# A change to a kernel

A Trainium2 kernel in raw Bass. Each change is traced through the code before it is run; then its result is given, and at the end why.

## The inputs

From the reference program:

~~~python
kernel_name = 'mk_gnn_preln_d4_gnn_r32_9c6296'
~~~

The reference program's inputs, by name, type and shape:

~~~text
x: float32 [3125, 128]
src: int32 [50000]
dst: int32 [50000]
edge_attr_16: float32 [50000, 16]
edge_attr_4: float32 [50000, 4]
edge_attr_8: float32 [50000, 8]
node_type_4: int32 [3125]
L1_gnn_W1: float32 [160, 128]
L1_gnn_b1: float32 [128]
L1_gnn_W2: float32 [128, 128]
L1_gnn_b2: float32 [128]
L2_gnn_W_l: float32 [128, 128]
L2_gnn_b_l: float32 [128]
L2_gnn_W_r: float32 [128, 128]
L2_gnn_b_r: float32 [128]
L2_gnn_att: float32 [4, 32]
L2_gnn_bias: float32 [128]
L3_gnn_W_up_s: float32 [32, 32]
L3_gnn_W_up_v: float32 [32, 32]
L3_gnn_W_r1: float32 [8, 8]
L3_gnn_W_r2: float32 [8, 128]
L3_gnn_W_dn_s: float32 [64, 64]
L3_gnn_W_dn_v: float32 [64, 32]
L3_gnn_W_sk_s: float32 [4, 32, 64]
L3_gnn_W_sk_v: float32 [4, 32, 32]
~~~

## The kernel

This version passes the check below. Parts that the changes do not touch are left out, as marked.

~~~python
from contextlib import ExitStack
import concourse.bass as bass
from concourse import mybir
F32 = mybir.dt.float32
BF16 = mybir.dt.bfloat16
I32 = mybir.dt.int32
F32R = mybir.dt.float32r
ALU = mybir.AluOpType
ACT = mybir.ActivationFunctionType
AX = mybir.AxisListType.X
P = 128
NODES, D = 3125, 128
# ... lines 13 to 16 left out
NV = NT + NBLK - 1
VB = 5
NB = NV // VB
DEPTH = 3
SB = 4
NS = -(-NV // SB)
# ... lines 23 to 25 left out
LAST = ((NB - 1) % DEPTH, (NB - 1) // DEPTH)
VG = -(-NV // P)
VW = VG * P
# ... lines 29 to 36 left out
FIRST = 5
# ... lines 38 to 51 left out
SBLK = -(-SLOTS // PER_BLK)
# ... lines 53 to 56 left out
GA = -(-(NVA + 1) // P)
# ... lines 58 to 61 left out
RING = 3
ABLK = NBLK * P
HW = D + 2
SA = 17
GRP = 7
NSRC = 448
LA = GRP * SA
LW = LA
PARTS_L = 2
VPG = P // 8
RG = -(-NV // VPG)
ROWS_RING = 5
GROUPS = ((0, 0, 64), (0, 64, 128), (1, 0, 64), (1, 64, 128), (2, 0, 64), (2, 64, 96), (2, 96, 128), (3, 0, NV - 3 * P))
DSLOT = 64
assert CB * CHUNKS == NBLK
assert GRP * NSRC >= NODES and all((s * 73 + 36) >> 11 == s * SUBW // NSRC for s in range(SUBS))
assert NB * VB == NV and (NB - PEEL) % DEPTH == 0 and AV <= BANKS - 1 and AB * AV < GA * P and SLOTS % 2 == 0 and NVA == NT + SUBS - 1 and SPAN * P <= 4096 and SUBS % PER_BLK == 0 and OBLK == 2 and OVER < P
def gnn_program(nc, x, edge_ids, last_dst, edge_attrs, species, w1a, w1b, b1, w2, row_params, wlr, wup,
                wr1, wr2, wdn_a, wdn_b, wsk, out):
    ctx = ExitStack()
    with ctx:
        def sb(name, shape, dt=F32):
            return ctx.enter_context(nc.sbuf_tensor(name, shape, dt))
        def sem(name):
# ... lines 86 to 91 stand in the diff
        gathered_rows = dram("gathered_rows", [P, NV * D])
        radial_rows = dram("radial_rows", [VG * P, 8 * P])
        radial_hidden = dram("radial_hidden", [VPG * RG * 8, P])
        dst_in_block = dram("dst_in_block", [VG * P * P], mybir.dt.int16)
        block_of_visit = dram("block_of_visit", [VG, P], I32)
        X = sb("X", [P, NBLK, D])
        SIZES = {}
        def place(name, shape, dt=F32):
            SIZES[name] = (sum(SIZES[n][1] for n in SIZES), -(-(shape[1] * shape[2] * shape[3] if len(shape) == 4 else shape[1] * shape[2] if len(shape) == 3 else shape[1]) // 8) * 8)
            return sb(name, shape, dt)
        ALL_W = 44208
        with nc.sbuf_tensor("ALL_R", [P, ALL_W], F32R) as ALL_R:
            pass
        HB = place("HB", [P, NBLK * HW])
        H = HB[:, 0:NBLK * D].rearrange("p (b d) -> p b d", b=NBLK)
        HT_AT = NV * 8 + NPAD + 136
        RX = place("RX", [P, HT_AT + 2 * NV * HEADS + 80])
        HT = (RX, HT_AT)
        with nc.sbuf_tensor("HOT_R", [P, 2 * VB * NSRC], F32R) as HOT_R:
            pass
        SCR = place("SCR", [P, 7688])
        AT = place("AT", [P, ROWS, NV + 1])
        EI = place("EI", [P, 5, VW])
        with nc.sbuf_tensor("GROUPED_GAP", [P, DEPTH * VB * (D + P) - 4 * VB * LA - 4], F32):
            with nc.sbuf_tensor("GROUPED_R", [P, 4 * VB * LA], F32R) as GROUPED_R:
# ... lines 117 to 126 left out
        src_idx = sb("src_idx", [P, NV + 1], I32)
        block_words = sb("block_words", [1, NB], I32)
# ... lines 129 to 132 left out
        iota_h = sb("iota_h", [P, NSRC + P], mybir.dt.int16)
# ... lines 134 to 136 left out
        bv = sb("bv", [P, GA])
# ... lines 138 to 160 left out
        def view(t, offset, dims, parts=P, dt=None):
            t, at = t if isinstance(t, tuple) else (t, 0)
            width = 1
            for n in t.shape[1:]:
                width *= n
            return bass.AP(t, offset + at, [[width, parts]] + [list(d) for d in dims])
        def adj(slot):
            return lambda c, m: exact((RX, slot * ABLK + c * m), [[1, m]])
        def first_adj(b):
            at = b % RING * P if b < NBLK else (RING + b - NBLK) * P
            return lambda c, m: exact((RX, c * WIDE + at), [[1, m]])
        H0 = view(HB, 0, [[HW, NBLK], [1, HW]])
        HIGH0_AT = 2 * VB * NSRC
        PART1_AT = SH * (NV + 1)
        IN_AT = (ROWS * (NV + 1) - PART1_AT) // D - NBLK
        assert HIGH0_AT + NPAD <= 7680 and (NBLK - IN_AT) * D + OBLK * 2 * HW <= 4 * NT + 600
        def high(p, c):
            return (AT, PART1_AT + c * D) if p else (SCR, HIGH0_AT + c * D)
# ... lines 179 to 184 left out
        def sel_tile(m):
            return EI, m % SEL_RING * P
        def exact(at, dims, parts=P):
            tensor, offset = at
            name = [n for n, u in (("HB", HB), ("RX", RX), ("SCR", SCR), ("AT", AT), ("EI", EI), ("G", G), ("begins", begins)) if u is tensor][0]
            return bass.AP(ALL_R, SIZES[name][0] + offset, [[ALL_W, parts]] + [list(d) for d in dims])
# ... lines 191 to 198 left out
        WORD_AT = RING * ABLK
# ... lines 200 to 206 left out
        WIDE = (RING * PER_BLK + OVER) * SUBW
        KEY_AT = 22 * (NV + 1)
        assert NBLK * WIDE <= SIZES["RX"][1] + NPAD + 1280 and ROWS * (NV + 1) - KEY_AT >= 16 * KEYS // 2
        assert all((m * 171 >> 12) == m // (RING * PER_BLK) for m in range(SUBS))
        def wide(at, n):
            return exact((RX, 0), [[WIDE, NBLK], [1, 64 * SUBW]])[:, :, bass.ds(at, n)]
# ... lines 213 to 225 left out
        holds, used = [None] * RING, [-1] * RING
        for i in range(LAYERS):
            nodes = list(range(NBLK)) if i % 2 else list(range(NBLK - 1, -1, -1))
            for b in list(range(NBLK, SBLK)) + nodes:
                n = len(STEPS)
                fetch, last = 0, -1
                if n < FIRST:
                    STEPS.append((i, b, None, 0, -1))
                    continue
                if b not in holds:
                    r = min(range(RING), key=lambda q: used[q])
                    last, holds[r] = max(used[r], FIRST - 1), b
                    fetch = sum(st[2] == r and st[3] > 0 for st in STEPS) + 1
                slot = holds.index(b)
                used[slot] = n
                STEPS.append((i, b, slot, fetch, last))
        N_STEP = len(STEPS)
        ROWS_OF = [P if b < SBLK - 1 else SLOTS * SUBW - b * P for b in range(SBLK)]
        stored = lambda r: len(range(r, SBLK, RING))
        SPREAD = FULL - FIRST
        BATCH_OF = [list(range(NB * (n - FIRST) // SPREAD, NB * (n + 1 - FIRST) // SPREAD)) if FIRST <= n < FULL else [] for n in range(N_STEP)]
        assert sum(BATCH_OF, []) == list(range(NB))
# ... lines 248 to 258 left out
        assert 2 * NSRC + LA <= 1280
        attr_rows = view(SCR, 0, [[N_ATTR * P, 2], [1, N_ATTR * P]])
        def id_rows(g):
            return view(HT, g * 3 * P, [[1, 3 * P]]).bitcast(I32)
        attr_fills = lambda groups: [(g, j) for g in groups for j in range(2, 7)]
        FILLS = attr_fills(range(2)) + [(g, j) for g in range(VG) for j in range(2)] + attr_fills(range(2, VG))
        KINDS_AT, KINDS_END, N_FILL = 10, 10 + 2 * VG, 7 * VG
        LAST_ATTRS = N_FILL - 5
        def of_kind(f):
            return KINDS_AT <= f < KINDS_END
        def nth(f):
            return f - KINDS_AT if of_kind(f) else f if f < KINDS_AT else f - 2 * VG
        def fill_bank(f):
            return nth(f) % 4 + (0 if of_kind(f) else 4)
        def key_bank(g):
            return g % 4
        def fill_copy(f):
            g, j = FILLS[f]
            n = 1 if j == 1 else 4
            if j < 2:
                w = P
                dst = view(EI, 4 * j * VW + g * P, [[VW, n], [1, w]])
            else:
                w = min(P, NV + 1 - g * P)
# ... lines 283 to 288 stand in the diff
        PARTS3_AT = OHD_AT + 2 * VB * P // 2
        HIGH_AT = PARTS3_AT + 2 * VB * 24
        LOW_AT = HIGH_AT + VB * SA
        LEFT_AT = LOW_AT + VB * SA
        GROUP_AT = LEFT_AT + VB * 16
        GROUPED_AT = GROUP_AT + VB * GRP
        assert GROUPED_AT <= DEPTH * VB * (D + P) - 4 * VB * LA
        def grouped(p, j):
            return GROUPED_R[:, (2 * p + j) * VB * LA:(2 * p + j + 1) * VB * LA]
        def OHD(p):
            return view(G, OHD_AT + p * VB * P // 2, [[1, VB * P // 2]]).bitcast(BF16).rearrange("p (v n) -> p v n", v=VB)
        def attr_parts(p):
            return view(G, PARTS3_AT + p * VB * 24, [[1, VB * 24]]).bitcast(BF16).rearrange("p (v n) -> p v n", v=VB)
        Z_AT = 0
        ROWS_AT = 2 * VB * D
        RADIAL_AT = ROWS_AT + (ROWS_RING - DEPTH) * VB * D
        NEAR_AT = 5888
        assert RADIAL_AT + RG * P <= 7680 and NEAR_AT + DEPTH * VB * P // 2 <= SH * (NV + 1)
        def score_rows(i):
            return view(G, i * VB * D, [[D, SB], [1, D]]) if i < DEPTH else view(SCR, ROWS_AT + (i - DEPTH) * VB * D, [[D, SB], [1, D]])
        def near(i):
            return view(AT, NEAR_AT + i * VB * P // 2, [[1, SB * P // 2]]).bitcast(mybir.dt.int16)
# ... lines 311 to 315 left out
        assert RB_AT + BACK * SB * D <= ROWS * (NV + 1)
# ... lines 317 to 330 left out
        SIZE = [min(SB, NV - SB * j) for j in range(NS)]
        GROUP_OF = [max(i for i in range(len(GROUPS)) if STARTS[i] <= SB * j) for j in range(NS)]
        FIRST_SUM = [GROUP_OF.index(i) for i in range(len(GROUPS))]
        RATED = [-(-(g * P + p1) // SB) for g, p0, p1 in GROUPS]
        assert all(v % SB == 0 for v in STARTS)
# ... lines 336 to 347 left out
        def rows_of(t, first, n, offset, dims):
# ... lines 349 to 352 left out
            return bass.AP(t, first * width + offset + at, [[width, n]] + [list(d) for d in dims])
        def back_rows(j):
            return AT, RB_AT + j % BACK * SB * D
        PAD = 96
        assert 2 * SB * PAD <= NBLK * 32 and DENS + 8 * (NBLK - 1) + PAD <= Z_PS
        def padded(j):
            return means, j % 2 * SB * PAD
        def OHS(j):
            return view(AT, SPECIES_AT + NPAD + SPECIES * OUTW + j % DEPTH * SB * P, [[P, SB], [1, P]])
# ... lines 362 to 376 left out
        assert SKIP_STEP * (NBLK + 1) < NB - DEPTH
# ... lines 378 to 383 left out
        S = {}
        def s(name):
            if name not in S:
                S[name] = sem(name)
            return S[name]
        block = ctx.enter_context(nc.Block())
        def batches(eng, body):
            for k in range(NB):
                body(k, k % DEPTH, k // DEPTH)
        uses = lambda p: (NB - 1 - p) // DEPTH + 1
# ... lines 394 to 410 left out
        def _(sp):
# ... lines 412 to 418 left out
            sp.dma_start(rowi[:, 2 * NT:2 * NT + VW], block_of_visit.rearrange("g v -> (g v)").rearrange("(o n) -> o n", o=1)).then_inc(s("blocks_in"), 16)
            def store_radial_rows(g):
                sp.wait_ge(s(f"attrs_in{g % 2}"), 16 * (g // 2 + 1))
                sp.dma_start(radial_rows[g * P:(g + 1) * P, :], view(SCR, (g % 2) * N_ATTR * P + 20 * P, [[1, 8 * P]])).then_inc(s(f"radial_rows_stored{g % 2}"), 16)
# ... lines 423 to 433 left out
            for b in range(SBLK):
                copied = sp.value_load(store_words[0:1, b:b + 1], min_val=PER_BLK // 2, max_val=SLOTS // 2) if b < NBLK else SLOTS // 2
                sp.wait_ge(s("pair_copied"), copied)
                at = b % RING * P if b < NBLK else (RING + b - NBLK) * P
                m = ROWS_OF[b]
                sp.dma_start(adjacency[b][:, 0:NBLK * m].rearrange("p (c n) -> p c n", c=NBLK), wide(at, m).bitcast(F32)).then_inc(s(f"block_moved{b % RING}"), 16)
            for r in range(RING):
                sp.wait_ge(s(f"block_moved{r}"), 16 * stored(r))
            sp.wait_ge(s("vectors_moved"), 16)
            for n, (i, b, slot, fetch, last) in enumerate(STEPS):
                if n == 2 * SBLK + RING + 1:
                    sp.wait_ge(s("block_updated"), 2 * NBLK)
                    sp.dma_start(view(AT, (SH + 1) * (NV + 1), [[1, 3 * (NV + 1)]]), vector_rows).then_inc(s("vectors_moved"), 16)
                if fetch:
                    sp.wait_ge(s("block_summed"), last + 1)
                    m = NBLK * ROWS_OF[b]
                    sp.dma_start(exact((RX, slot * ABLK), [[1, m]]).bitcast(F32), adjacency[b][:, 0:m]).then_inc(s(f"block_moved{slot}"), 16)
            SP_HIDDEN = RG // 2 + DEPTH + 2
            def load_rows(j):
                v, w = SB * j, SIZE[j] * D
                sp.wait_ge(s(f"rows_stored{j % ROWS_RING}"), 16 * (j // ROWS_RING + 1))
# ... lines 455 to 457 left out
            sp.wait_ge(s("attrs_summed"), NB)
            sp.dma_start(view(AT, SPECIES_AT + NPAD + SPECIES * OUTW, [[1, VW]], 1).bitcast(I32),
                         block_of_visit.rearrange("g v -> (g v)").rearrange("(o n) -> o n", o=1)).then_inc(s("blocks_in"), 16)
            for i in range(2):
                src = XL
                for c in range(CHUNKS):
                    sp.wait_ge(s("table_ready"), CHUNKS * i + c + 1)
                    sp.dma_start(tables[i][c * CB * P:(c + 1) * CB * P, :].rearrange("(b p) d -> p b d", p=P),
                                 src[:, c * CB:(c + 1) * CB]).then_inc(s("table_written"), 16)
                if i == 0:
                    sp.wait_ge(s("attrs_summed"), NB)
                    sp.dma_start(view(AT, SPECIES_AT, [[1, NPAD]]).bitcast(I32), species.partition_broadcast(P)).then_inc(s("species_loaded"), 16)
                    sp.dma_start(view(AT, SKIP_AT, [[1, SPECIES * OUTW]]), wsk).then_inc(s("species_loaded"), 16)
                    sp.dma_start(radial, radial_rows.rearrange("v (a e) -> (v a) e", e=P)[0:RG * P, :].rearrange("(g p) e -> p g e", p=P)).then_inc(s("radial_loaded"), 16)
                    sp.wait_ge(s("radial_zeroed"), 1)
                    for j in range(VPG):
                        sp.dma_start(wr1_s[8 * j:8 * j + 8, 8 * j:8 * j + 8], wr1.rearrange("(a q) c -> a q c", q=VB)[:, 0, 0:8]).then_inc(s("radial_loaded"), 16)
                    for k in range(NS + DEPTH):
                        if k < NS:
                            if k >= DEPTH:
                                sp.wait_ge(s("z_hot"), k - DEPTH + 1)
                            w = SIZE[k] * P
                            sp.dma_start(near(k % DEPTH)[:, 0:w], dst_in_block[k * SB * P:k * SB * P + w].partition_broadcast(P)).then_inc(s(f"near_in{k % DEPTH}"), 16)
# ... lines 481 to 487 stand in the diff
                        if k == SP_HIDDEN:
                            sp.wait_ge(s("radial_hidden_ready"), RG // 2)
                            sp.dma_start(radial_hidden.rearrange("(g p) e -> p g e", p=P), radial).then_inc(s("hidden_stored"), 16)
                    for k in range(NS + 2, N_STEPS):
                        for j in sums_at(k):
                            load_rows(j)
                    for i in range(ROWS_RING):
                        sp.wait_ge(s(f"rows_stored{i}"), 16 * len(range(i, NS, ROWS_RING)))
                    sp.wait_ge(s("hidden_stored"), 16)
                if i == 1:
                    def load_hidden(k, p, m):
                        if late(k, DEPTH):
                            sp.wait_ge(s("conv_weights_made"), k - DEPTH + 1)
                        sp.dma_start(bc(SCR, CH_AT + p * P, [[1, P]], 8 * VB),
                                     radial_hidden[bass.ds(k * 8 * VB, 8 * VB), :]).then_inc(s(f"hidden_back{p}"), 16)
                    batches(sp, load_hidden)
            for piece_no, (b0, b1) in enumerate(END_PARTS):
                b1 = min(b1, NBLK - 1)
                sp.wait_ge(s("result_ready"), piece_no + 1)
                sp.dma_start(out[b0 * P:b1 * P, :].rearrange("(b p) d -> p b d", p=P), X[:, b0:b1, :]).then_inc(s("out_written"), 16)
            sp.dma_start(out[(NBLK - 1) * P:NODES, :], X[0:NODES - (NBLK - 1) * P, NBLK - 1, :]).then_inc(s("out_written"), 16)
# ... lines 509 to 511 left out
        def _(pool):
# ... lines 513 to 517 left out
            pool.memset(ident[:], 0.0).then_inc(s("constants_made"), 1)
            pool.memset(ones_row[:], 1.0).then_inc(s("constants_made"), 1)
            pool.memset(AT[:, 16:17, :], 1.0).then_inc(s("constants_made"), 1)
            pool.iota(iota_h[:, 0:NSRC], pattern=[[1, NSRC]], base=1, channel_multiplier=0).then_inc(s("constants_made"), 1)
            pool.iota(iota_h[:, NSRC:NSRC + P], pattern=[[1, P]], base=0, channel_multiplier=0).then_inc(s("constants_made"), 1)
            pool.memset(zeros_b[:], 0.0).then_inc(s("constants_made"), 1)
            pool.wait_ge(s("constants_made"), 6)
            pool.affine_select(out=ident[:], in_=ident[:], compare_op=ALU.not_equal, fill=1.0, base=0,
                               pattern=[[-1, P]], channel_multiplier=1).then_inc(s("constants_made"), 1)
            pool.wait_ge(s("pairs_found"), 1)
            for g in range(GA):
                at = bass.IndirectOffsetOnAxis(ap=stvi[:, g:g + 1], axis=0)
                pool.indirect_dma_start(built_ids(g), None, edge_ids, at).then_inc(s("built_ids_in"), 16)
            pool.wait_ge(s("tiles_found"), 1)
            for g in range(VG):
                at = bass.IndirectOffsetOnAxis(ap=tvi[:, g:g + 1], axis=0)
                pool.indirect_dma_start(id_rows(g), None, edge_ids, at).then_inc(s("ids_in"), 16)
            for g in range(VG):
                at = bass.IndirectOffsetOnAxis(ap=tvi[:, g:g + 1], axis=0)
                if g >= 2:
                    pool.wait_ge(s("fill_turned"), 5 * (g - 1))
# ... lines 539 to 552 stand in the diff
                if k >= ROWS_RING:
                    pool.wait_ge(s("z_read"), k - ROWS_RING + 1)
                    pool.wait_ge(s(f"rows_stored{i}"), 16 * m)
# ... lines 556 to 562 stand in the diff
                pool.wait_ge(s("table_written"), written(i + 1))
                def gather(k, p, m):
                    if late(k, DEPTH):
                        pool.wait_ge(s("messages_ready"), k - DEPTH + 1)
                    for q in range(VB):
                        pool.indirect_dma_start(G[:, p, q, :], None, tables[i],
                                                bass.IndirectOffsetOnAxis(ap=src_idx[:, VB * k + q:VB * k + q + 1], axis=0)
                                                ).then_inc(s(f"{name}_gathered{p}"), 16)
                batches(pool, gather)
        @block.scalar
        def _(act):
            load_all(act)
            def deviation(n):
                act.wait_ge(s("var_ready"), n + 1)
                act.activation(small[:, 4, :], small[:, 3, :], ACT.Sqrt).then_inc(s("std_ready"), 1)
            def norm_part(n):
                to = H0[:, :, 0:D] if n == 0 else H
                if n:
                    deviation(n)
                act.wait_ge(s("norm_scales"), n + 1)
                for b in range(4 * ACT_GROUPS):
# ... lines 584 to 609 left out
            def copy_picked(g):
                act.wait_ge(s("mt_ready"), 7 + g)
                act.wait_ge(s("src_means_picked"), g + 2)
                act.copy(view(SCR, g * NSRC, [[1, NSRC]], 16), PS[0:16, 6 + g % 2, 0:NSRC]).then_inc(s("mt_ready"), 1)
            def dst_hot(k):
# ... lines 615 to 618 left out
                for q in range(VB):
                    ins = act.activation(OHD(p)[:, q], iota[:], ACT.Abs, bias=view(EI, 3 * VW + VB * k + q, [[1, 1]]), scale=-1.0)
                ins = act.activation(hot_src(p, VB - 1), iota_h[:, 0:NSRC], ACT.Abs, bias=view(EI, 2 * VW + VB * k + VB - 1, [[1, 1]]), scale=-1.0)
                ins.then_inc(s("dst_hot"), 1)
                act.wait_ge(s("dst_hot"), 2 * k + 1)
                act.activation(hot_src(p, VB - 1), hot_src(p, VB - 1), ACT.Relu, bias=1.0, scale=-1.0)
                act.activation(OHD(p), OHD(p), ACT.Relu, bias=1.0, scale=-1.0).then_inc(s("dst_hot"), 1)
            def copy_low(n):
                i, b = STEPS[n][0:2]
                w = HW if i == 0 else D
                act.wait_ge(s("block_summed"), n + 1)
# ... lines 630 to 632 left out
            def select_over(n):
                i, b = STEPS[n][0:2]
                u = n - OBLK * (i + 1)
                if u >= 2:
                    act.wait_ge(s("block_summed"), (u - 2) // NBLK * SBLK + OBLK + (u - 2) % NBLK + 1)
# ... lines 638 to 643 left out
            for j in range(SLOTS // 2):
                word = act.value_load(pair_words[0:1, j:j + 1], min_val=0, max_val=(RING * PER_BLK + OVER) << 16)
                act.wait_ge(s("visit_built"), (word & 1023) + 1)
                b = 2 * j // PER_BLK
                if 2 * j % PER_BLK == 0 and RING <= b < NBLK:
                    act.wait_ge(s(f"block_moved{b % RING}"), 16 * (b // RING))
# ... lines 650 to 657 left out
            for n in range(N_STEP):
                if n + 1 < N_STEP:
                    if STEPS[n + 1][1] < NBLK:
                        select_over(n + 1)
                    if n + 1 == FIRST:
                        for r in range(RING):
                            act.wait_ge(s(f"block_moved{r}"), 16 * stored(r))
                        act.wait_ge(s("block_summed"), FIRST)
# ... lines 666 to 681 left out
            def sum_one_hot(j):
                v, n = SB * j, SIZE[j]
# ... lines 684 to 686 left out
                for q in range(n):
                    ins = act.activation(hot[:, q], iota[:], ACT.Abs, bias=view(EI, 3 * VW + v + q, [[1, 1]]), scale=-1.0)
# ... lines 689 to 729 left out
            def weights_and_hot(k, p):
# ... lines 731 to 734 left out
                for q in range(VB):
                    ins = act.activation(OH[:, p, q, :], iota[:], ACT.Abs, bias=view(EI, 3 * VW + VB * k + q, [[1, 1]]), scale=-1.0)
# ... lines 737 to 745 left out
            weights_and_hot(NB - 1, LAST[0])
# ... lines 747 to 761 left out
        def _(dve):
# ... lines 763 to 806 left out
            dve.tensor_copy(bv[:], stvi[:])
# ... lines 808 to 822 left out
            dve.tensor_tensor(begun, view(jumps, 0, [[0, 2], [1, OVER]]), view(bv, 0, [[1, 2], [0, OVER]]), ALU.is_equal)
            done(dve.tensor_tensor(crossed, view(jumps, 0, [[0, 2], [1, OVER]]), view(bv, 0, [[1, 2], [0, OVER]]), ALU.is_le))
            dve.tensor_reduce(stv[:, 6, 0:2], begun, AX, ALU.add)
            done(dve.tensor_reduce(stv[:, 1, 0:2], crossed, AX, ALU.add))
            dve.tensor_tensor(cmp[:, 0:GA], view(PS, 2 * 512, [[0, GA], [1, NT]]), view(bv, 0, [[1, GA], [0, NT]]), ALU.is_lt)
            done(dve.tensor_tensor(stv[:, 2, 0:2], bv[:, 0:2], stv[:, 1, 0:2], ALU.subtract))
# ... lines 829 to 832 left out
            done(dve.scalar_tensor_tensor(turn, turn, -float(RING * PER_BLK), stv[:, 2, 0:2], ALU.mult, ALU.add))
            done(dve.tensor_tensor(stv[:, 3, 0:2], stv[:, 1, 0:2], turn, ALU.subtract))
            done(dve.tensor_scalar(stv[:, 3, 0:2], stv[:, 3, 0:2], float(RING * PER_BLK - 1), None, ALU.add))
# ... lines 836 to 845 left out
            done(dve.tensor_tensor(stv[:, 3, :], bv[:], stv[:, 0, :], ALU.subtract))
# ... lines 847 to 897 left out
            for g in range(GA):
                dve.scalar_tensor_tensor(key_rows(g)[:, 0:P], view(HB, (2 * GA + g) * P, [[1, P]]), stv[:, 3, g:g + 1], view(HB, g * P, [[1, P]]),
                                         ALU.is_equal, ALU.mult).then_inc(s("keys_ready"), 1)
# ... lines 901 to 903 left out
            done(dve.tensor_copy(block_words[:], view(begins, B0, [[VB, NB]], 1).bitcast(I32)))
            for q in range(1, VB):
                done(dve.tensor_scalar(rowi[:, 0:NB], view(begins, B0 + q, [[VB, NB]], 1).bitcast(I32), 5 * q, None, ALU.logical_shift_left))
                done(dve.tensor_tensor(block_words[:], block_words[:], rowi[:, 0:NB], ALU.bitwise_or))
# ... lines 908 to 911 left out
            kind_word = lambda i: view(HB, i * VG * P, [[P, VG], [1, P]])
            sixteenth, group = kind_word(0).bitcast(I32), kind_word(1).bitcast(I32)
            va, vb, vc = kind_word(2), kind_word(3), kind_word(4)
            done(dve.tensor_copy(view(dst_rows, 0, [[1, VG * 3 * P]]), view(HT, 0, [[1, VG * 3 * P]]).bitcast(I32)))
            dve.tensor_copy(st[0], id_part(0))
            dve.tensor_scalar(sixteenth, raw_src, 4, None, ALU.arith_shift_right)
            done(dve.tensor_tensor(st[3], id_part(1), view(tv, 5 * VG, [[1, VG], [0, P]]), ALU.add))
            dve.tensor_copy(view(RX, 20 * P, [[1, VG * P // 2]]).bitcast(mybir.dt.int16).rearrange("p (g v) -> p g v", g=VG), st[3])
            dve.tensor_scalar(group, sixteenth, 73.0, 36.0, ALU.mult, ALU.add)
            done(dve.tensor_scalar(va, st[3], 0.0, None, ALU.is_ge))
            dve.tensor_scalar(sixteenth, group, 11, None, ALU.arith_shift_right)
            done(dve.scalar_tensor_tensor(vb, st[3], float(P - 1), va, ALU.is_le, ALU.mult))
            done(dve.tensor_copy(vc, sixteenth))
            dve.tensor_scalar(st[2], vc, -float(NSRC), 1.0, ALU.mult, ALU.add)
            done(dve.scalar_tensor_tensor(vc, vb, -64.0, vc, ALU.mult, ALU.add))
            dve.tensor_tensor(st[2], st[2], st[0], ALU.add)
            dve.tensor_scalar(st[1], vc, 64.0, None, ALU.add)
            dve.tensor_scalar(invalid_neg[:], vb, 1.0, BIG, ALU.subtract, ALU.mult)
            done(dve.tensor_tensor(va, id_part(1), id_part(2), ALU.not_equal))
            dve.tensor_tensor(st[4], va, vb, ALU.mult).then_inc(s("kinds_ready"), 1)
            dve.wait_ge(s("kinds_ready"), 1)
# ... lines 933 to 938 stand in the diff
                return dve.tensor_tensor(dst, view(iota, 0, [[0, VB], [1, P]]), view(EI, kind * VW + VB * k, [[1, VB], [0, P]]), ALU.is_equal)
            dve.wait_ge(s("constants_made"), 10)
            dve.wait_ge(s("keys_copied"), GA)
            for i in range(2):
                dve.wait_ge(s(f"radial_rows_stored{i}"), 32)
            for v in range(NVA):
                if v >= HOTS:
                    dve.wait_ge(s("visit_built"), v - HOTS + 1)
                dve.tensor_scalar(src_hot(v), iota_h[:, NSRC:NSRC + P], KS[:, 1, v:v + 1], None, ALU.is_equal)
                dve.tensor_scalar(key_hot(v), iota_h[:, 0:KEYS], KS[:, 0, v:v + 1], None, ALU.is_equal).then_inc(s("visit_hot"), 1)
            dve.wait_ge(s("normed_act"), ACT_GROUPS)
            sixteenth, rest, over_rows = stv[:, 7, 0:2], stv[:, 5, 1:2], stv[:, 6, 0:2]
            over_sub = view(SCR, HIGH0_AT, [[1, OVER]])
            in_slot = view(SCR, HIGH0_AT + 16, [[OVER, 2], [1, OVER]])
            done(dve.tensor_tensor(over_sub, jumps[:], iota[:, 1:1 + OVER], ALU.subtract))
            done(dve.tensor_scalar(rest, stv[:, 5, 0:1], -float(SUBW), bv[:, 0:1], ALU.mult, ALU.add))
            done(dve.tensor_scalar(sixteenth, iota[:, 0:2], float(PER_BLK), stv[:, 5, 0:1], ALU.mult, ALU.add))
            done(dve.tensor_tensor(in_slot, view(iota, 0, [[0, 2], [1, OVER]]), per_part(7, 2, OVER), ALU.is_equal))
            done(dve.tensor_tensor(in_slot, in_slot, view(SCR, HIGH0_AT, [[0, 2], [1, OVER]]), ALU.mult))
            done(dve.tensor_reduce(over_rows, in_slot, AX, ALU.add))
            done(dve.tensor_scalar(over_rows, over_rows, float(SUBW), rest, ALU.mult, ALU.add))
            for j in range(OBLK):
                done(dve.tensor_scalar(node_of_row[:, j], iota[:, 0:NBLK], -float(P), over_rows[:, j:j + 1], ALU.mult, ALU.add))
            high0, low0 = exact((SCR, HIGH0_AT), [[D, NBLK], [1, D]]), exact((HB, 0), [[HW, NBLK], [1, D]])
            dve.memset(exact((SCR, HIGH0_AT + NBLK * D), [[1, 2]]).bitcast(F32), 0.0)
            dve.memset(exact((HB, D), [[HW, NBLK], [1, HW - D]]).bitcast(F32), 1.0)
            for j in range(OBLK):
                dve.memset(exact(over_sums(j), [[1, 2 * HW]]).bitcast(F32), 0.0)
            dve.tensor_copy(high0, H0[:, :, 0:D])
            done(dve.tensor_tensor(X[:], X[:], H0[:, :, 0:D], ALU.add))
            done(dve.tensor_tensor(low0, H0[:, :, 0:D], high0.bitcast(F32), ALU.subtract))
            dve.memset(small[:, 7, :], 0.0).then_inc(s("sage_ready"), 1)
            dve.wait_ge(s("pair_copied"), SLOTS // 2)
# ... lines 972 to 977 stand in the diff
                    dve.wait_ge(s("attrs_summed"), k - 1)
                attrs = lambda n: view(AT, VB * k, [[1, VB], [NV + 1, n]])
                member = view(G, GROUP_AT, [[GRP, VB], [1, GRP], [0, SA]])
                part16 = lambda j: attr_parts(p)[:, :, j * 16:(j + 1) * 16]
                left = view(G, LEFT_AT, [[16, VB], [1, 16]])
                half = lambda at: view(G, at, [[SA, VB], [1, SA]])
                by_group = lambda at: view(G, at, [[SA, VB], [0, GRP], [1, SA]])
                into = lambda j: grouped(p, j).rearrange("p (v g a) -> p v g a", v=VB, g=GRP)
                def src_hot_of(q):
                    return dve.tensor_scalar(hot_src(p, q), iota_h[:, 0:NSRC], view(EI, 2 * VW + VB * k + q, [[1, 1]]), None, ALU.is_equal)
                dve.tensor_tensor(view(G, GROUP_AT, [[GRP, VB], [1, GRP]]), view(iota, 0, [[0, VB], [1, GRP]]),
                                  view(EI, VW + VB * k, [[1, VB], [0, GRP]]), ALU.is_equal)
                split = mark(dve.tensor_scalar(half(HIGH_AT).bitcast(I32), attrs(SA).bitcast(I32), 12, 12, ALU.logical_shift_right,
                                               ALU.logical_shift_left))
                src_hot_of(0)
                dve.wait_ge(s("dve_step"), split)
                split = mark(dve.tensor_tensor(half(LOW_AT), attrs(SA), half(HIGH_AT), ALU.subtract))
                dve.tensor_tensor(into(0), member, by_group(HIGH_AT), ALU.mult)
                dve.wait_ge(s("dst_hot"), 2 * k + 1)
                left_made = mark(dve.tensor_tensor(left, attrs(16), part16(0), ALU.subtract))
                src_hot_of(1)
# ... lines 999 to 1050 left out
            def attr_means():
                dve.wait_ge(s("attrs_summed"), NB)
                by_dst = view(PS, 4 * 512, [[DSLOT, NBLK], [16, 3], [1, 16]])
                dve.tensor_copy(view(SUMS, 0, [[1, NSRC]], LA), PS[0:LA, 2, 0:NSRC])
                done(dve.tensor_scalar(view(SUMS, NSRC, [[1, NSRC]], LA), PS[0:LA, 2, 0:NSRC], 1.0, None, ALU.max))
                done(dve.reciprocal(view(SUMS, NSRC, [[1, NSRC]], LA), view(SUMS, NSRC, [[1, NSRC]], LA)))
                dve.tensor_copy(view(SUMS, 2 * NSRC, [[SA, GRP], [1, SA]], LA), view(ident, SA - 1, [[SA, GRP], [0, SA]], LA)).then_inc(s("means_ready"), 1)
# ... lines 1058 to 1063 left out
            for n in range(N_STEP):
                if n + 1 < N_STEP:
                    if n + 1 == FIRST:
                        for r in range(RING):
                            dve.wait_ge(s(f"block_moved{r}"), 16 * stored(r))
                        dve.wait_ge(s("block_summed"), FIRST)
# ... lines 1070 to 1077 left out
                if n == FULL + 2:
                    dve.wait_ge(s("src_means_picked"), 1)
                    src_sums = view(SUMS, 0, [[1, NSRC]], LA)
                    dve.tensor_tensor(src_sums, src_sums, PS[0:LA, 2, 0:NSRC], ALU.mult).then_inc(s("means_ready"), 1)
# ... lines 1082 to 1112 left out
            dve.wait_ge(s("xl_copied"), 7)
            dve.wait_ge(s("xr_copied"), 7)
            done(dve.tensor_tensor(H[:], XL, XR[:, :, 0:D], ALU.add))
            done(dve.scalar_tensor_tensor(H[:], H[:], 0.2, H[:], ALU.mult, ALU.max))
            done(dve.tensor_tensor(H[:], H[:], view(rows_s, D, [[0, NBLK], [1, D]]), ALU.mult))
            done(dve.tensor_reduce(self_score[:], H[:].rearrange("p b (h c) -> p b h c", h=HEADS), AX, ALU.add))
            def hot_by_dst(k):
                w = SIZE[k] * P
                dve.wait_ge(s(f"near_in{k % DEPTH}"), 16 * (k // DEPTH + 1))
                if k >= DEPTH:
                    dve.wait_ge(s("z_made"), k - DEPTH + 1)
                dve.tensor_scalar(view(OH, k % DEPTH * VB * P, [[1, w]]), near(k % DEPTH)[:, 0:w], tv[:, 0, 0:1], None, ALU.is_equal).then_inc(s("z_hot"), 1)
            def begin(g):
                if g == 0:
                    done(dve.memset(begins[:, 0:VG * HEADS * P + 1], -BIG))
                inner = view(begins, g * HEADS * P + 1, [[P, HEADS], [1, P - 1]])
                done(dve.tensor_tensor(inner, view(dst_rows, (3 * g + 1) * P + 1, [[0, HEADS], [1, P - 1]]),
                                       view(dst_rows, (3 * g + 1) * P, [[0, HEADS], [1, P - 1]]), ALU.not_equal))
                done(dve.tensor_scalar(inner, inner, -BIG, None, ALU.mult))
            leaky = []
            def rate(k):
# ... lines 1134 to 1140 stand in the diff
                    dve.tensor_tensor(z(k, [[D, n], [1, D]]), view(PS, Z_PS, [[D, n], [1, D]]), score_rows(i)[:, 0:n], ALU.add).then_inc(s("z_read"), 1)
                if 1 <= k <= NS:
                    n1 = SIZE[k - 1]
                    dve.wait_ge(s("dve_step"), leaky[k - 1])
                    rows = z(k - 1, [[D, n1], [1, D]])
                    weighted = mark(dve.tensor_tensor(rows, rows, view(rows_s, D, [[0, n1], [1, D]]), ALU.mult))
                for d, piece in enumerate((scan_visits, carry_over, take_carries, below_maxima, place_maxima)):
                    for i in group_at(k, d):
                        piece(i)
                if k < NS:
                    dve.wait_ge(s("z_read"), k + 1)
                    rows = z(k, [[1, n * D]])
                    leaky.append(mark(dve.scalar_tensor_tensor(rows, rows, 0.2, rows, ALU.mult, ALU.max)))
                if 1 <= k <= NS:
                    dve.wait_ge(s("dve_step"), weighted)
                    dve.tensor_reduce(view(HT, SB * HEADS * (k - 1), [[1, n1 * HEADS]]), z(k - 1, [[C, n1 * HEADS], [1, C]]), AX, ALU.add).then_inc(s("scored"), 1)
            def list_ends():
                for g in range(VG):
                    dve.tensor_copy(view(HB, SIDE_AT + g * 4, [[1, 4]]), view(dst_rows, g * 3 * P + P, [[0, 4]]))
                    ins = dve.tensor_copy(view(HB, SIDE_AT + (VG + g) * 4, [[1, 4]]), view(dst_rows, g * 3 * P + 2 * P - 1, [[0, 4]]))
                ins.then_inc(s("ends_listed"), 1)
# ... lines 1162 to 1164 left out
            def join_ends():
# ... lines 1166 to 1171 left out
                for b in range(1, len(GROUPS)):
                    ins = dve.tensor_scalar(view(AT, KEEP_AT + b, [[1, 1]]), PS[:, 2, STARTS[b]:STARTS[b] + 1], tv[:, 0, 0:1], None, ALU.is_equal)
# ... lines 1174 to 1185 left out
            def pack_words():
# ... lines 1187 to 1189 left out
                shifted = view(AT, at + VW, [[1, NS]], 1).bitcast(I32)
                block = lambda q: view(AT, at + q, [[SB, NS]], 1).bitcast(I32)
                done(dve.tensor_copy(word, block(0)))
                for q in range(1, SB):
# ... lines 1194 to 1252 left out
            def place_maxima(i):
# ... lines 1254 to 1265 left out
                dve.tensor_tensor(m, m, view(EI, 4 * VW + v0, [[1, n], [0, HEADS]]), ALU.mult).then_inc(s("maxima_placed"), 1)
            def rescale(i):
                v = STARTS[i] - 1
                word = dve.value_load(sum_words[0:1, v // SB:v // SB + 1])
                block = (word >> (5 * (v % SB))) & 31
# ... lines 1271 to 1274 left out
                acc = PSF[:, bass.ds(at, D)].rearrange("p (h c) -> p h c", h=HEADS)
                dve.tensor_tensor(acc, acc, view(AT, FACTOR_AT, [[1, HEADS], [0, C]]), ALU.mult)
                both = PSF[:, bass.ds(dens, 8)]
                dve.tensor_tensor(both[:, 0:HEADS], both[:, 0:HEADS], view(AT, FACTOR_AT, [[1, HEADS]]), ALU.mult)
                dve.tensor_tensor(both[:, HEADS:8], both[:, HEADS:8], view(AT, ARG_AT, [[1, HEADS]]), ALU.subtract).then_inc(s("rescaled"), 1)
            def weigh(j):
                i, v, n = GROUP_OF[j], SB * j, SIZE[j]
# ... lines 1282 to 1285 left out
            done(dve.memset(view(means, 0, [[1, 2 * SB * PAD]]), 0.0))
# ... lines 1287 to 1347 left out
            def by_species(g):
                w = min(2, NBLK - 2 * g) * P
                for kind in range(SPECIES):
                    ins = dve.scalar_tensor_tensor(view(AT, HM_AT + (g % 2 * SPECIES + kind) * 2 * P, [[1, w]]),
                                                   view(AT, SPECIES_AT + g * 2 * P, [[1, w]]), float(kind),
                                                   view(HT, g * 2 * P, [[1, w]]), ALU.is_equal, ALU.mult)
# ... lines 1354 to 1359 left out
            def where_to_add(k):
                word = dve.value_load(block_words[0:1, bass.ds(k, 1)])
# ... lines 1362 to 1372 left out
            def message(k, p, m):
# ... lines 1374 to 1401 left out
                if k + 1 < NB:
# ... lines 1403 to 1409 left out
            for q, at_adds in enumerate([where_to_add(NB - 1)] * VB):
                add_up(NB, q, *at_adds)
# ... lines 1412 to 1431 left out
        def _(pe):
# ... lines 1433 to 1481 left out
            turn_fills(0, KINDS_AT)
            pe.wait_ge(s("words_made"), 1)
            for g in range(GA):
                pe.wait_ge(s("keys_ready"), g + 1)
                if g >= 4:
                    pe.wait_ge(s("keys_copied"), g - 3)
                for j in range(2):
                    ins = pe.transpose(PS[:, key_bank(g), j * P:(j + 1) * P], key_rows(g)[:, j * P:(j + 1) * P], ident[:])
                ins.then_inc(s("keys_turned"), 1)
            turn_fills(KINDS_AT, N_FILL)
            for k in range(AB):
                _, words = nc.values_load_multi_w_load_instructions(bank_words[0:1, k * BANK_W:(k + 1) * BANK_W], engines=[mybir.EngineType.PE], min_val=0, max_val=(BANKS - 1) * 512,
                                                                    skip_runtime_bounds_check_because="a masked and shifted bank number, or the count of a slot")
                pe.wait_ge(s("banks_zeroed"), words[AV] & 255)
                for q in range(min(AV, NVA - AV * k)):
                    v = AV * k + q
                    pe.wait_ge(s("visit_hot"), v + 1)
                    pe.matmul(PSF[:, bass.ds(words[q], KEYS)], src_hot(v), key_hot(v), start=False, stop=False,
                              skip_group_check=True).then_inc(s("visit_built"), 1)
            def attr_sums(k):
                p = k % 2
# ... lines 1503 to 1509 stand in the diff
                                  start=False, stop=False, skip_group_check=True)
                for q in range(VB):
                    b = (word >> (5 * q)) & 31
                    ins = pe.matmul(PSF[:, bass.ds(b * DSLOT + 4 * 512, 48)], OHD(p)[:, q], attr_parts(p)[:, q],
                                    start=False, stop=False, skip_group_check=True)
                ins.then_inc(s("attrs_summed"), 1)
            def turn_means(g):
                w = min(4, NBLK - 4 * g)
                if g >= 2:
                    pe.wait_ge(s("mt_ready"), g - 1)
                for b in range(w):
                    ins = pe.transpose(PS[0:32, 4 + g % 2, b * P:(b + 1) * P], means[:, 4 * g + b, :], ident[:])
                ins.then_inc(s("means_turned"), 1)
            def pick_means(g):
                if g == 0:
                    pe.wait_ge(s("means_ready"), 3)
                if g >= 2:
                    pe.wait_ge(s("mt_ready"), 7 + g - 1)
                pe.matmul(PS[0:16, 6 + g % 2, 0:NSRC], ident[0:LA, g * SA:g * SA + 16], view(SUMS, 0, [[1, NSRC]], LA),
                          start=True, stop=True).then_inc(s("src_means_picked"), 1)
            pe.wait_ge(s("pair_copied"), SLOTS // 2)
            pe.wait_ge(s("sage_ready"), 1)
            for n, (i, b, slot, fetch, last) in enumerate(STEPS):
                if fetch:
                    pe.wait_ge(s(f"block_moved{slot}"), 16 * (stored(slot) + fetch))
# ... lines 1535 to 1540 left out
                for j, c in enumerate(order):
                    if i and n % SBLK == 0 and j in (0, NBLK - 2):
                        pe.wait_ge(s("block_updated"), NBLK * i - (2 if j == 0 else 0))
                    ins = pe.matmul(PS[0:m, n % 2, 0:2 * w], (adj(slot) if slot is not None else first_adj(b))(c, m), both(i % 2, c, w), start=j == 0, stop=j == NBLK - 1 and not node)
# ... lines 1545 to 1551 left out
                ins.then_inc(s("block_summed"), 1)
                if n == FIRST:
# ... lines 1554 to 1556 left out
                if n == FULL + 1:
                    pe.wait_ge(s("means_ready"), 1)
                    pe.matmul(PS[0:LA, 2, 0:NSRC], view(SUMS, 2 * NSRC, [[1, LA]], LA), view(SUMS, NSRC, [[1, NSRC]], LA),
# ... lines 1560 to 1599 left out
            def spread_ends():
# ... lines 1601 to 1604 left out
                for i in range(2):
                    ins = pe.matmul(PS[:, 2 + i, 0:NV], ones_row[:], view(EI, (3 + i) * VW, [[1, NV]], 1), start=True, stop=True)
                ins.then_inc(s("ends_spread2"), 1)
            def turned(k):
# ... lines 1609 to 1615 left out
                for q in range(SIZE[k]):
# ... lines 1617 to 1626 left out
            def weighted_sums(j):
                i, v, n = GROUP_OF[j], SB * j, SIZE[j]
# ... lines 1629 to 1637 left out
                for q in range(n):
                    b = (word >> (5 * q)) & 31
                    pe.matmul(PSF[:, bass.ds(b * P, P)], OHS(j)[:, q], view(AT, back_rows(j)[1] + q * D, [[1, D]]), start=False, stop=False, skip_group_check=True)
                    ins = pe.matmul(PSF[:, bass.ds(b * 8 + DENS, PAD)], OHS(j)[:, q], view(padded(j)[0], padded(j)[1] + q * PAD, [[1, PAD]]),
# ... lines 1642 to 1731 left out
            sums(NB - 2, before(*LAST)[0])
            sums(NB - 1, LAST[0])
# ... lines 1734 to 1802 left out
~~~

## The check

Each version is built for the chip and then run in the instruction-level simulator with its race detector on. The run must end, and the outputs must be finite and agree with the reference within bounds. A version can fail by a data race, a semaphore race, a deadlock, NaN or inf, wrong values, a read of memory that it has not written, or a refusal by the build. The simulator fills memory that was never written with NaN and refuses most reads of bytes that still belong to an earlier tile. The race detector takes semaphore waits and drains, with what follows from them, as order. Queue order serves between TensorE's matmuls and transposes, except in the row-tile case below; on another engine it does not order a compute instruction's write after an earlier compute instruction's read, whatever the distance. It also counts as data races, when nothing orders them, two engines on one PSUM bank and 32-partition quadrant, reads included; two matmuls from different row tiles of one tiling mode into one bank and quadrant; and two Pool instructions in which different Q7 cores both read or both write the same 16 partitions, the cores being counted from each operand's start partition. A wait on an engine's compute instruction covers its earlier compute instructions. Most reads of SBUF or PSUM bytes last written under another tensor's name are refused, padding included.

## Change 1, to the kernel above

~~~diff
--- before.py
+++ after.py
@@ -86,6 +86,7 @@
             return ctx.enter_context(nc.semaphore(name))
         def dram(name, shape, dt=F32):
             return nc.dram_tensor(name, shape, dt).ap()
+        group_table = dram("group_table", [4 * P, NSRC])
         tables = [dram(f"table{i}", [NPAD, D]) for i in range(2)]
         adjacency = dram("adjacency", [SBLK, P, ABLK])
         vector_rows = dram("vector_rows", [P, 3 * (NV + 1)])
@@ -283,6 +284,7 @@
                 row = (0, 4, 8, 12, SH)[j - 2]
                 dst = view(AT, row * (NV + 1) + g * P, [[NV + 1, n], [1, w]])
             return dst, view(PS, fill_bank(f) * 512, [[P, n], [1, w]])
+        hot_fetches = lambda i: len(range(i, NB, 2)) if i < 2 else 0
         def hot_src(p, q):
             return HOT_R[:, (p * VB + q) * NSRC:(p * VB + q + 1) * NSRC]
         OHD_AT = 0
@@ -481,7 +483,7 @@
                         if k >= DEPTH:
                             n = k - DEPTH
                             slot, w = n % ROWS_RING, SIZE[n] * D
-                            sp.wait_ge(s(f"score_gathered{slot}"), 16 * SB * (n // ROWS_RING) + 16 * SIZE[n])
+                            sp.wait_ge(s(f"rows_gathered{slot}"), 16 * hot_fetches(slot) + 16 * SB * (n // ROWS_RING) + 16 * SIZE[n])
                             sp.dma_start(gathered_rows[:, n * SB * D:n * SB * D + w], score_rows(slot).rearrange("p a b -> p (a b)")[:, 0:w]).then_inc(s(f"rows_stored{slot}"), 16)
                             for j in sums_at(n + 2):
                                 load_rows(j)
@@ -539,14 +541,19 @@
                     pool.wait_ge(s(f"radial_rows_stored{g % 2}"), 16 * (g // 2))
                 pool.indirect_dma_start(view(SCR, (g % 2) * N_ATTR * P, [[1, N_ATTR * P]]), None, edge_attrs, at).then_inc(s(f"attrs_in{g % 2}"), 16)
             pool.memset(wr1_s[:], 0.0).then_inc(s("radial_zeroed"), 1)
+            for i in range(2):
+                pool.wait_ge(s(f"radial_rows_stored{i}"), 32)
+            for c in range(4):
+                pool.tensor_scalar(HOT_R[:, c * NSRC:(c + 1) * NSRC], iota_h[:, 0:NSRC], bv[:, c:c + 1], None, ALU.is_equal).then_inc(s("groups_made"), 1)
+            pool.wait_ge(s("groups_made"), 4)
+            pool.dma_start(group_table.rearrange("(c p) n -> p c n", p=P), HOT_R[:, 0:4 * NSRC].rearrange("p (c n) -> p c n", c=4).bitcast(F32)).then_inc(s("groups_stored"), 16)
             pool.wait_ge(s("idx_made"), 1)
-            for r in range(RING):
-                pool.wait_ge(s(f"block_moved{r}"), 16 * stored(r))
-            pool.wait_ge(s("block_summed"), FIRST)
+            pool.wait_ge(s("groups_stored"), 16)
             for k in range(NB):
                 if k >= 2:
                     pool.wait_ge(s("attrs_summed"), k - 1)
-                pool.tensor_scalar(hot_src(k % 2, 3), iota_h[:, 0:NSRC], view(EI, 2 * VW + VB * k + 3, [[1, 1]]), None, ALU.is_equal).then_inc(s("src_hot_pool2"), 1)
+                at = view(EI, 2 * VW + VB * k + 3, [[1, 1]]).bitcast(I32)
+                pool.indirect_dma_start(hot_src(k % 2, 3).bitcast(F32), None, group_table, bass.IndirectOffsetOnAxis(ap=at, axis=0)).then_inc(s(f"rows_gathered{k % 2}"), 16)
             pool.wait_ge(s("table_written"), written(1))
             for k in range(NS):
                 i, m = k % ROWS_RING, k // ROWS_RING
@@ -556,7 +563,7 @@
                 for q in range(SIZE[k]):
                     v = SB * k + q
                     pool.indirect_dma_start(score_rows(i)[:, q], None, tables[0],
-                                            bass.IndirectOffsetOnAxis(ap=src_idx[:, v:v + 1], axis=0)).then_inc(s(f"score_gathered{i}"), 16)
+                                            bass.IndirectOffsetOnAxis(ap=src_idx[:, v:v + 1], axis=0)).then_inc(s(f"rows_gathered{i}"), 16)
             pool.wait_ge(s("species_loaded"), 32)
             pool.tensor_copy(view(AT, SPECIES_AT, [[1, NPAD]]), view(AT, SPECIES_AT, [[1, NPAD]]).bitcast(I32)).then_inc(s("species_ready"), 1)
             for i, name in ((1, "conv"),):
@@ -933,6 +940,7 @@
             dve.wait_ge(s("x_loaded"), 32)
             norm(0)
             dve.wait_ge(s("fill_copied_act"), N_FILL)
+            dve.tensor_copy(view(EI, 2 * VW + 3, [[VB, NB]]).bitcast(I32), view(EI, 2 * VW + 3, [[VB, NB]]))
             dve.tensor_copy(src_idx[:], EI[:, 0, 0:NV + 1]).then_inc(s("idx_made"), 1)
             dve.wait_ge(s("constants_made"), 8)
             def one_hot(dst, kind, k):
@@ -972,6 +980,7 @@
             dve.memset(PS[:, 2, :], 0.0)
             dve.memset(PS[:, 4:8, :], 0.0).then_inc(s("sums_zeroed"), 1)
             dve.wait_ge(s("visit_built"), NVA)
+            dve.wait_ge(s("groups_stored"), 16)
             def attr_batch(k):
                 p = k % 2
                 if k >= 2:
@@ -1134,7 +1143,7 @@
                 z = lambda j, dims: view(SCR, Z_AT + j % 2 * VB * D, dims)
                 if k < NS:
                     i, n = k % ROWS_RING, SIZE[k]
-                    dve.wait_ge(s(f"score_gathered{i}"), 16 * SB * (k // ROWS_RING) + 16 * n)
+                    dve.wait_ge(s(f"rows_gathered{i}"), 16 * hot_fetches(i) + 16 * SB * (k // ROWS_RING) + 16 * n)
                     dve.wait_ge(s("z_made"), k + 1)
                     if k >= 2:
                         dve.wait_ge(s("scored"), k - 1)
@@ -1503,7 +1512,7 @@
                 word = pe.value_load(block_words[0:1, k:k + 1])
                 pe.wait_ge(s("attrs_hot"), k + 1)
                 pe.wait_ge(s("dst_hot"), 2 * k + 2)
-                pe.wait_ge(s("src_hot_pool2"), k + 1)
+                pe.wait_ge(s(f"rows_gathered{k % 2}"), 16 * (k // 2 + 1))
                 for q in range(VB):
                     for j in range(PARTS_L):
                         pe.matmul(PS[0:LA, 2, 0:NSRC], grouped(p, j)[:, q * LA:(q + 1) * LA], hot_src(p, q),
~~~

### Trace

1. The diff, hunk by hunk.
 - DRAM `group_table`, [512, 448], is added.
 - `hot_fetches(i)` is added: how many of the NB batches use slot i, for i below 2.
 - SP's store of gathered rows waits on `rows_gathered{slot}` with an offset, in place of `score_gathered{slot}`.
 - Pool waits `radial_rows_stored0/1` >= 32, writes HOT_R columns 0..1791 in four `tensor_scalar`, and stores them by DMA to `group_table`. The waits on `block_moved` and `block_summed` are removed, and `hot_src(k % 2, 3)` is now gathered from DRAM.
 - The score gathers increment `rows_gathered{i}`.
 - DVE converts EI row 2, columns 5k+3, in place to int32 before `idx_made`.
 - DVE waits `groups_stored` before `attr_batch`.
 - `rate` waits on the renamed semaphore with the offset.
 - PE waits `rows_gathered{k % 2}` >= 16*(k//2+1).

2. Sizes. 3125 nodes give NBLK = 25. NT is on a hidden line; with four groups ending at NV - 384, and NV = 5*NB = NT + 24, the value 415 fits (NT = 391, NB = 83). Then VG = 4 and VW = 512. The constants 73 and 11 with NSRC = 448 fit SUBW = 16, so SUBS = 196, NVA = 586 and GA = 5. `bv[:, c:c+1]` for c = 0..3 is in bounds.

3. Are the table's values right? `iota_h[:, 0:NSRC]` holds 1..448. `bv` is a copy of `stvi` before that becomes a tile index, and it is compared with visit numbers; its fill is not printed, but p + 128c is what its uses require. Row r would hold a 1 in column r-1. The key `st[2]` is src - 448*group + 1, hence 1..448, inside 512 rows. The old comparison puts its 1 in the same column. The values agree.

4. Is the index legal and written in time? `dve.tensor_copy(view(EI, 2 * VW + 3, [[VB, NB]]).bitcast(I32), ...)` comes after `fill_copied_act` >= N_FILL and before the increment of `idx_made`, which Pool waits for. A wait on a DVE instruction covers earlier ones. Columns 3, 208 (k = 41) and 413 (k = 82) are in the row. ACT reads q = 4, DVE visibly reads q = 0 and 1, and Pool reads q = 3, so no printed float reader is harmed. Element i to element i at equal width is a safe in-place conversion.

5. Do the semaphore counts hold? Slot 0 receives 42 hot gathers (k = 0, 2, .., 82) and slot 1 receives 41; slots 2..4 receive none. PE at k = 0 waits 16 on slot 0, at k = 41 waits 336 on slot 1, at k = 82 waits 672 on slot 0. Gather k is issued only after `attrs_summed` >= k-1, when PE has finished k-2 and so passed its wait. At most one hot gather per slot is in flight. The Trainium skill's page "DMA: Bandwidth & Descriptors" warns about two in-flight DMAs sharing one semaphore; here the previous one is complete.

6. Score part: for k = 0 the wait is 16*42 + 64 = 736; for slot 2, k = 2, it is 64. All four gathers of a visit group are counted, and reuse is held by `rows_stored`. Score gathers come after `table_written`, and the table side is behind the SAGE steps. The offset matches both SP and DVE. This closes.

7. Are the table's bytes free when Pool writes them? HOT_R is allocated in a `with` that ends just before `SCR = place("SCR", [P, 7688])`. HOT_R therefore covers SCR columns 0..4479, which the old code also relied on through HIGH0_AT = 2*VB*NSRC. The four new writes cover SCR columns 0..1791.

8. Who uses SCR 0..1791 just before? The attribute gathers: `view(SCR, (g % 2) * N_ATTR * P, [[1, N_ATTR * P]])`. Group 2 goes to half 0, starting at column 0. SP stores only columns from 20*P onwards as radial rows, 8*P wide. PE turns the other attributes for the fills j = 2..6. The j = 2 fill of group 2 fills AT rows 0..3, from attributes in the low part of the half, within the range Pool overwrites.

9. What orders those PE reads before Pool's writes? Pool's printed waits are `fill_turned` >= 5*(g - 1): 5 for g = 2 and 10 for g = 3. Ten covers the attribute fills of groups 0 and 1 only. The next waits are `radial_rows_stored0/1` >= 32. Those increments come from SP after `attrs_in{g % 2}` >= 32, and printed `store_radial_rows` contains no wait for PE. So they prove that the gather landed and that SP read its radial part, not that PE turned group 2.

10. Could PE be ahead anyway? PE runs `turn_fills(0, KINDS_AT)`, then waits `words_made`, turns the keys after `keys_ready`, then the kinds fills, whose source ends at `kinds_ready`, and only afterwards the attribute fills of groups 2 and 3 (f = 18..27). DVE has long work before `kinds_ready`. Pool needs only two DMA stores. Pool is likely to overtake PE. The caller of `store_radial_rows` lies in left-out lines 423-433, but the printed helper gives no PE order.

11. Does `idx_made` save it? Formerly Pool's first HOT_R write was after `idx_made`, which follows `fill_copied_act` >= N_FILL, hence all turned fills. Now the four `pool.tensor_scalar` and the store stand before `pool.wait_ge(s("idx_made"), 1)`. The protection is passed too late. The Pool write and PE read of SCR column 0, group 2, are unordered.

12. Removed waits: `block_moved` and `block_summed` >= FIRST used to hold off HOT_R writes during visit building. DVE also waits `radial_rows_stored` before `src_hot(v)`, which hints at one-hot tiles in SCR; their address is left out, so this stays a second possible overlap, not a finding.

13. Engine legality: Pool writes SBUF only, the DMA reads HOT_R under its own name with equal widths, and the DRAM table is complete before the gathers through `groups_stored` >= 16. DVE's batch waits for it too.

14. Weighing. Step 11 is reached first: Pool overwrites group 2's attributes with no order against PE's transposes. Should Pool win, PE would also read bytes under another name, or wrong attributes, but the missing order is the primary fault. The forecast is a data race on SCR/HOT_R columns 0..1791.

Verdict before the run: it fails with a data race (chance of passing: 10 in 100).

### Result

The version failed with a data race.

~~~text
RaceCondition: Single-core race (core 0)
WRITE(HOT_R) without proper synchronization with prior op READ(SCR) which is PE instruction #84, but this WRITE is only synchronized with PE instructions through #53.
Prior Instruction I-27204 :  PE Matmult wait:S[fill_copied_act]>=7 out=[dt.float32@PS_set+3072:[[4096, 128], [1, 128]]] in=[dt.float32@ident_set:[[128, 128], [1, 128]], dt.float32@SCR_set:[[7688, 128], [1, 128]]] start_tensor_calc=True stop_tensor_calc=True is_transpose=True tile_size=(128, 128) tile_position=(0, 0) 
Current Instruction I-1518 :  PL TensorScalarPtr wait:S[radial_rows_stored1]>=32 out=[dt.float32r@HOT_R_set:[[4480, 128], [1, 448]]] in=[dt.int16@iota_h_set:[[576, 128], [1, 448]], dt.float32@bv_set:[[5, 128], [1, 1]]] op0=AluOpType.is_equal reverse0=False op1=AluOpType.bypass reverse1=False apply_transpose=False is_tensor_scalar_addr=False is_scalar_tensor_tensor=False is_tensor_tensor_scan=False negate_second_output=False  update:S[groups_made]++1
~~~

## Trying a fix

Step 11 found it: PE #84 is the transpose reading `SCR`, I-1518 the first `HOT_R` table write, synchronized with PE only through #53. The repair must put the table after the removed `block_moved` and `block_summed` waits, because step 12's visit building likely uses these bytes too.

~~~diff
--- before.py
+++ after.py
@@ -544,4 +544,7 @@
             for i in range(2):
                 pool.wait_ge(s(f"radial_rows_stored{i}"), 32)
+            for r in range(RING):
+                pool.wait_ge(s(f"block_moved{r}"), 16 * stored(r))
+            pool.wait_ge(s("block_summed"), FIRST)
             for c in range(4):
                 pool.tensor_scalar(HOT_R[:, c * NSRC:(c + 1) * NSRC], iota_h[:, 0:NSRC], bv[:, c:c + 1], None, ALU.is_equal).then_inc(s("groups_made"), 1)
@@ -981,5 +984,4 @@
             dve.memset(PS[:, 4:8, :], 0.0).then_inc(s("sums_zeroed"), 1)
             dve.wait_ge(s("visit_built"), NVA)
-            dve.wait_ge(s("groups_stored"), 16)
             def attr_batch(k):
                 p = k % 2
@@ -1077,4 +1079,5 @@
                             dve.wait_ge(s(f"block_moved{r}"), 16 * stored(r))
                         dve.wait_ge(s("block_summed"), FIRST)
+                        dve.wait_ge(s("groups_stored"), 16)
                     for k in BATCH_OF[n + 1]:
                         attr_batch(k)
~~~

`block_summed` >= 5 covers PE's earlier transposes and adjacency reads; `block_moved` covers SP's stores. DVE's `groups_stored` wait moves behind its own FIRST wait, since the first five steps likely need DVE and the old place could deadlock. ACT's first hot tile starts at column 1792, beyond the table. Semaphore counts stay as they were. What remains is the values: `bv` and the padding visits' keys rest on left-out lines. A pass is likelier than not. Chance of passing: 77 in 100.

The patched version passed the check.

The run confirms that the restored waits and the moved `groups_stored` wait pass together; neither was tested alone, and the patched version was not run on a chip. The patch cures the race. It gives up building the table before the first five summing steps; the gathered one-hot tiles stay. That visit building uses these bytes, and that the old DVE wait could deadlock, remain guesses at left-out lines. The message alone asks for less than the try's "must": a wait on `idx_made`, which follows all the fill copies, would also order the reported transpose, so the later place rests on the first of these guesses.

## Why change 1 failed

The rule is the checker's: only waits and drains, with what follows from them, order two engines. Before the change `idx_made`, behind `fill_copied_act` >= N_FILL, stood ahead of every printed Pool write to hot tiles, and so did `block_summed`, a PE count. The Trainium skill's "Trainium Architecture — The Big Picture" calls unsynced access to the same memory a real hazard, so a chip could transpose overwritten attributes (not run).

The trace in hindsight. The trace's forecast was right; steps 9 and 11 decided it. Step 2 is false in "SUBS = 196, NVA = 586" if, as it assumes, SUBW = 16: `SUBS % PER_BLK == 0` is asserted, and PER_BLK is then likely 8, but 196 % 8 = 4. 200 fits, giving 590 with the guessed NT = 391, and GA stays 5. Step 10 is false in "Pool needs only two DMA stores": those stores also wait on `attrs_in`, hence on both remaining gathers. NT and NB in steps 2 and 5 rest on left-out lines; so does `bv`'s fill in step 3, though the passing run agrees with it. The open caller of `store_radial_rows` in step 10 is settled: it gave no order that covered the transpose. Step 12's possible overlap is not settled, since the patched version restores the removed waits. The bound `NBLK * WIDE <= SIZES["RX"][1] + NPAD + 1280` does let the wide adjacency run past RX into the SCR columns that HOT_R covers.

To carry over. When new work on a queue is placed ahead of an existing wait and writes memory that other work uses, under the same or another name, list the earlier readers and writers of those bytes on every engine and DMA queue and check that the waits still in front cover each one; a wait showing that a DMA read its own part says nothing of another engine's reads unless that DMA was itself ordered after them.
